# A change to a kernel

A Trainium2 kernel in raw Bass. Each change is traced through the code before it is run; then its result is given, and at the end why.

## The inputs

From the reference program:

~~~python
kernel_name = 'mk_gnn_preln_d4_gnn_r32_91e867'
~~~

The reference program's inputs, by name, type and shape:

~~~text
x: float32 [3125, 96]
src: int32 [100000]
dst: int32 [100000]
edge_attr_32: float32 [100000, 32]
edge_attr_96: float32 [100000, 96]
L1_gnn_W1: float32 [96, 96]
L1_gnn_b1: float32 [96]
L1_gnn_W2: float32 [96, 96]
L1_gnn_b2: float32 [96]
L1_gnn_W3: float32 [96, 96]
L1_gnn_b3: float32 [96]
L2_gnn_W1: float32 [96, 96]
L2_gnn_b1: float32 [96]
L2_gnn_W2: float32 [96, 96]
L2_gnn_b2: float32 [96]
L3_gnn_mW1: float32 [128, 96]
L3_gnn_mb1: float32 [96]
L3_gnn_mW2: float32 [96, 96]
L3_gnn_mb2: float32 [96]
L3_gnn_gW1: float32 [128, 96]
L3_gnn_gb1: float32 [96]
L3_gnn_gW2: float32 [96, 1]
L3_gnn_gb2: float32 [1]
L3_gnn_uW1: float32 [192, 96]
L3_gnn_ub1: float32 [96]
L3_gnn_uW2: float32 [96, 96]
L3_gnn_ub2: float32 [96]
L3_gnn_ln_g: float32 [96]
L3_gnn_ln_b: float32 [96]
~~~

## The kernel

This version passes the check below. Parts that the changes do not touch are left out, as marked.

~~~python
import concourse.bass as bass
from concourse import mybir
from contextlib import ExitStack
N = 3125
D = 96
DE = 32
E = 100000
NP = 125
NT = N // NP
EP = 128
GT = 8
NG = 98
ET = NG * GT
SUB = 4
NPAIR = ET // 2
CW = N + 3
BANK = 512
HOPS = 10
ALPHA = 0.1
BETA = 0.9
THETA = BETA ** HOPS + ALPHA * sum(BETA ** i for i in range(HOPS))
LIFT = 64.0
EPS = 1e-5
LOADS = 25
FAR = 8192.0
SPAN = 64
RING = 7
LAG = 2
KEPT = 6
SLOTS = 3
STEPS = 8191
WIN = 20
NW = -(-N // WIN)
WB = 4
WG = 12
ROUND = 12582912.0
WROW = 28
PAIRS = 65535
GROUPS = [(m, min(4, NT - m)) for m in range(0, NT, 4)]
CHUNKS = [(0, 8), (8, 16), (16, 22), (22, 25)]
# ... lines 41 to 44 left out
ALU = mybir.AluOpType
ACT = mybir.ActivationFunctionType
AX = mybir.AxisListType.X
def spread(ap, n):
    return ap.unsqueeze(2).to_broadcast([ap.shape[0], ap.shape[1], n])
def within(nc, value, most):
    return nc.s_assert_within(value, 0, most, skip_runtime_bounds_check_because=
                              "the tables that the bounds are read from hold it in this range for any edges")
class Chain:
    def __init__(self, engine, sem):
        self.engine, self.sem, self.count = engine, sem, 0
    def __call__(self, instruction):
        self.count += 1
        instruction.then_inc(self.sem, 1)
        self.engine.wait_ge(self.sem, self.count)
def inverse_root(nc, link, act_in, act_out, dve, value, root, inv, tmp, nth):
    dve.sem_inc(act_in, 1)
    dve.wait_ge(act_out, nth)
    link(nc.vector.reciprocal(inv, root))
# ... lines 64 to 67 left out
def normalize_relu(nc, link, act_in, act_out, dve, x, h, square, s, nth, relu=True):
    mean, var, root, inv, tmp = (s[:, i, :] for i in range(5))
    link(nc.vector.reduce_sum(mean, x, AX))
    link(nc.vector.tensor_scalar(mean, mean, 1.0 / D, None, ALU.mult))
    link(nc.vector.tensor_tensor(h, x, spread(mean, D), ALU.subtract))
    link(nc.vector.tensor_tensor(square, h, h, ALU.mult))
    link(nc.vector.reduce_sum(var, square, AX))
    link(nc.vector.tensor_scalar(var, var, 1.0 / D, EPS, ALU.mult, ALU.add))
    inverse_root(nc, link, act_in, act_out, dve, var, root, inv, tmp, nth)
    if relu:
        link(nc.vector.scalar_tensor_tensor(out=h, in0=h, scalar=0.0, in1=spread(inv, D),
                                            op0=ALU.max, op1=ALU.mult))
    else:
        link(nc.vector.tensor_tensor(h, h, spread(inv, D), ALU.mult))
class Memory:
    def __init__(self, nc, ctx, stage):
        self.nc, self.ctx, self.stage = nc, ctx, stage
    def sb(self, name, shape, dt):
        return self.ctx.enter_context(self.nc.sbuf_tensor(f"{self.stage}_{name}", shape, dt))
    def ps(self, name, shape, dt):
        return self.ctx.enter_context(self.nc.psum_tensor(f"{self.stage}_{name}", shape, dt))
    def sem(self, name):
        return self.ctx.enter_context(self.nc.semaphore(f"{self.stage}_{name}"))
def count_edges(nc, g, x, src, dst, dst_groups):
    with ExitStack() as ctx:
# ... lines 93 to 116 left out
        before = low[:, 2600:2728]
# ... lines 118 to 128 left out
        sums = m.ps("sums", [128, WB, BANK], F32)
# ... lines 130 to 133 left out
        root_asked = m.sem("root_asked"); root_done = m.sem("root_done")
        parts = m.sem("parts"); turned = m.sem("turned"); spans = m.sem("spans"); rows = m.sem("rows")
        tables = m.sem("tables"); placed = m.sem("placed"); degrees = m.sem("degrees")
        ready = [m.sem(f"ready{i}") for i in range(2)]
# ... lines 138 to 142 left out
        def slot_parts(of, at):
            slot = within(nc, of.snap(at), BANK)
            return slot, [hot[i][:, bass.ds(slot, WIN * NT)] for i in range(2)], near[:, bass.ds(slot, 256)]
        def windows(of, i, n=WG, lows=False):
            row = wins[0:1, bass.ds(i * WROW, n + 1 + n if lows else n + 1)]
            _, got = nc.values_load_multi_w_load_instructions(
                row, engines=[of], min_val=0, max_val=NW * NPAIR,
                skip_runtime_bounds_check_because="the table is made on the chip from the numbers of pairs")
            return [v & PAIRS for v in got[0:n + 1]], got[n + 1:]
        @block.sync
        def _(sp):
            sp.dma_start(groups_i, dst_groups).then_inc(loaded, 16)
            sp.dma_start(src_i, src).then_inc(loaded, 16)
            sp.dma_start(dst_i, dst).then_inc(loaded, 16)
            sp.dma_start(g["x"][:, :, :], x.rearrange("(t p) d -> p t d", p=NP)).then_inc(loaded, 16)
        @block.gpsimd
        def _(pool):
            nc.gpsimd.iota(first, [[WIN, NW]], base=0, channel_multiplier=0,
                           allow_small_or_imprecise_dtypes=True).then_inc(made, 1)
            nc.gpsimd.iota(last, [[WIN, NW]], base=WIN - 1, channel_multiplier=0,
                           allow_small_or_imprecise_dtypes=True).then_inc(made, 1)
            nc.gpsimd.iota(tile_no, [[1, GT]], base=0, channel_multiplier=GT,
                           allow_small_or_imprecise_dtypes=True).then_inc(made, 1)
            nc.gpsimd.memset(ident[:, :], 0.0).then_inc(placed, 1)
            nc.gpsimd.memset(before, 1.0).then_inc(placed, 1)
            nc.gpsimd.memset(starts, 1.0).then_inc(placed, 1)
            nc.gpsimd.memset(starts_far, 1.0).then_inc(placed, 1)
            nc.gpsimd.memset(zeros, 0.0).then_inc(made, 1)
            pool.wait_ge(placed, 4)
            nc.gpsimd.affine_select(out=ident[:, :], in_=ident[:, :], compare_op=ALU.not_equal, fill=1.0,
                                    base=0, pattern=[[-1, 128]], channel_multiplier=1).then_inc(made, 1)
            nc.gpsimd.affine_select(out=before, in_=before, compare_op=ALU.is_gt, fill=0.0,
                                    base=0, pattern=[[1, 128]], channel_multiplier=-1).then_inc(made, 1)
            nc.gpsimd.affine_select(out=starts, in_=starts, compare_op=ALU.is_gt, fill=0.0,
                                    base=0, pattern=[[1, NW + 1]], channel_multiplier=-1).then_inc(made, 1)
            nc.gpsimd.affine_select(out=starts_far, in_=starts_far, compare_op=ALU.is_gt, fill=0.0,
                                    base=-128, pattern=[[1, NW + 1]], channel_multiplier=-1).then_inc(made, 1)
            nc.gpsimd.iota(start_at[:, :], [[-WIN * NT, NW]], base=0, channel_multiplier=0,
                           allow_small_or_imprecise_dtypes=True).then_inc(made, 1)
            nc.gpsimd.iota(iota, [[1, WIN * NT]], base=0, channel_multiplier=0,
                           allow_small_or_imprecise_dtypes=True).then_inc(made, 1)
            nc.gpsimd.iota(pairs2, [[1, 128], [0, 2]], base=0, channel_multiplier=0,
                           allow_small_or_imprecise_dtypes=True).then_inc(made, 1)
        @block.scalar
        def _(act):
            def empty(w, b, wide, end):
                act.wait_ge(used, end + 2)
                to = g["counts"][0:NP, :].rearrange("p (h w) -> p h w", w=CW)[:, :, bass.ds(w * WIN, wide)]
                got = sums[0:NP, b, 0:WIN * NT].rearrange("p (t h) -> p h t", h=NT)[:, :, 0:wide]
                nc.scalar.activation(to, got, ACT.Copy).then_inc(emptied[b], 1)
            act.wait_ge(tables, 1)
            with act.Fori(0, NW // WG) as i:
                bounds, _ = windows(mybir.EngineType.Activation, i)
                for j in range(WG):
                    empty(i * WG + j, j % WB, WIN, bounds[j + 1])
            bounds, _ = windows(mybir.EngineType.Activation, NW // WG, NW % WG)
            for j in range(NW % WG):
                w = NW - NW % WG + j
                empty(w, j % WB, min(WIN, N - w * WIN), bounds[j + 1])
            act.wait_ge(root_asked, 1)
            nc.scalar.activation(g["s"][:, 2, :], g["s"][:, 1, :], ACT.Sqrt).then_inc(root_done, 1)
        @block.vector
        def _(dve):
# ... lines 206 to 245 left out
            for a, (w0, n) in enumerate(part_w):
# ... lines 247 to 255 left out
                link(nc.vector.tensor_scalar(row[:, 1:2], row[:, 1:2], ROUND, -ROUND, ALU.add, ALU.add))
            dve.sem_inc(spans, 1)
            dve.wait_ge(rows, 1)
            table = wins[:, :].rearrange("a (w k) -> a w k", k=WROW)
            whole, left = NW // WG, NW % WG
# ... lines 261 to 310 left out
        def _(pe):
            pe.sem_inc(used, 2)
            for b in range(WB):
                pe.sem_inc(emptied[b], 1)
            pe.wait_ge(made, 11)
            pe.wait_ge(parts, 1)
# ... lines 317 to 321 left out
            pe.wait_ge(spans, 1)
            def row(to, column, matrix, start=True, stop=True):
                return nc.tensor.matmul(to, column, matrix, start=start, stop=stop)
            far = part_w[1][1]
            row(wins_ps[0:1, 0:NW + 1], span[:, 0, 1:2], starts, stop=False)
# ... lines 327 to 329 left out
            row(steps_ps[0:1, 0:NG + 1], strides, before[0:NG, 0:NG + 1])
            row(steps_ps[0:1, 128:128 + NG], lowest, ident[0:NG, 0:NG]).then_inc(rows, 1)
            pe.wait_ge(tables, 1)
            at, upto, turn = (pe.alloc_register(k) for k in ("at", "upto", "turn"))
# ... lines 334 to 365 left out
def power_iterations(nc, g):
    with ExitStack() as ctx:
# ... lines 368 to 376 left out
        sums = m.ps("sums", [128, 8, BANK], F32)
# ... lines 378 to 381 left out
        block = ctx.enter_context(nc.Block())
        ngr = len(GROUPS)
        @block.scalar
        def _(act):
            def square_root(nth):
                act.wait_ge(root_asked, nth)
                nc.scalar.activation(s[:, 2, :], s[:, 1, :], ACT.Sqrt).then_inc(root_done, 1)
            def highs(seen, to):
                for q, (m0, n) in enumerate(GROUPS):
                    act.wait_ge(value, seen + (q + 1))
                    nc.scalar.activation(half[to][:, m0:m0 + n, 0:D], t[:, m0:m0 + n, :],
                                         ACT.Copy).then_inc(high, 1)
            square_root(1)
            highs(0, 0)
            square_root(2)
            with act.Fori(0, HOPS // 2) as i:
                highs(i * (2 * ngr) + ngr, 1)
                highs(i * (2 * ngr) + 2 * ngr, 0)
            square_root(3)
        @block.vector
        def _(dve):
            link = Chain(dve, chain)
            nc.vector.memset(ones[:, :], 1.0).then_inc(set_up, 1)
            var, root, inv, tmp = (s[:, i, :] for i in range(1, 5))
            link(nc.vector.tensor_scalar(degin[:, :], indeg[:, :], 1.0, None, ALU.max))
            link(nc.vector.tensor_copy(var, degin[:, :]))
            inverse_root(nc, link, root_asked, root_done, dve, var, root, inv, tmp, 1)
            link(nc.vector.tensor_copy(rc[:, :], inv))
            link(nc.vector.tensor_scalar(tmp, rc[:, :], LIFT, None, ALU.mult))
            seen = 0
            for m0, n in GROUPS:
                nc.vector.tensor_tensor(t[:, m0:m0 + n, :], h[:, m0:m0 + n, :], spread(tmp[:, m0:m0 + n], D),
                                        ALU.mult).then_inc(value, 1)
            for q, (m0, n) in enumerate(GROUPS):
                dve.wait_ge(high, q + 1)
                nc.vector.tensor_tensor(half[0][:, m0:m0 + n, D:2 * D], t[:, m0:m0 + n, :],
                                        half[0][:, m0:m0 + n, 0:D], ALU.subtract).then_inc(split, 1)
            link(nc.vector.tensor_scalar(h[:, :, :], t[:, :, :], ALPHA, None, ALU.mult))
            dve.wait_ge(degrees, 1)
            link(nc.vector.tensor_copy(outdeg[:, :], sums[0:NP, 7, 0:NT]))
            link(nc.vector.tensor_scalar(var, outdeg[:, :], 1.0, None, ALU.max))
            inverse_root(nc, link, root_asked, root_done, dve, var, root, inv, tmp, 2)
            link(nc.vector.tensor_tensor(gain[:, :], inv, rc[:, :], ALU.mult))
            link(nc.vector.tensor_scalar(gain[:, :], gain[:, :], BETA, None, ALU.mult))
            dve.sem_inc(drained, 2)
            dve.wait_ge(drained, 2)
            def hop(done, to):
                for q, (m0, n) in enumerate(GROUPS):
                    g0 = 4 * ((q + to + 1) % 2)
                    v = t[:, m0:m0 + n, :]
                    dve.wait_ge(summed, done + (q + 1))
                    both = sums[0:NP, g0:g0 + n, 0:2 * D].rearrange("p n (a d) -> p n d a", a=2)
                    nc.vector.reduce_sum(v, both, AX).then_inc(drained, 1)
                    dve.wait_ge(drained, done + (q + 3))
                    nc.vector.tensor_tensor(v, v, spread(gain[:, m0:m0 + n], D), ALU.mult).then_inc(scaled, 1)
                    dve.wait_ge(scaled, done + (q + 1))
                    nc.vector.tensor_tensor(v, v, h[:, m0:m0 + n, :], ALU.add).then_inc(value, 1)
                    dve.wait_ge(high, done + (q + 1 + ngr))
                    nc.vector.tensor_tensor(half[to][:, m0:m0 + n, D:2 * D], v, half[to][:, m0:m0 + n, 0:D],
                                            ALU.subtract).then_inc(split, 1)
            with dve.Fori(0, HOPS // 2) as i:
                hop(i * (2 * ngr), 1)
                hop(i * (2 * ngr) + ngr, 0)
            link(nc.vector.tensor_tensor(tmp, degin[:, :], rc[:, :], ALU.mult))
            link(nc.vector.tensor_scalar(tmp, tmp, 1.0 / (THETA * LIFT), None, ALU.mult))
            link(nc.vector.tensor_tensor(t[:, :, :], t[:, :, :], spread(tmp, D), ALU.mult))
            link(nc.vector.tensor_tensor(x[:, :, :], x[:, :, :], t[:, :, :], ALU.add))
            normalize_relu(nc, link, root_asked, root_done, dve, x[:, :, :], h[:, :, :], t[:, :, :], s, 3)
        @block.tensor
        def _(pe):
            pe.wait_ge(set_up, 1)
            for m0 in range(NT):
                for k in range(NT):
                    last = nc.tensor.matmul(sums[:, 7, m0:m0 + 1], counts[0:NP, k * CW + m0 * NP:k * CW + m0 * NP + 128],
                                            ones[:, :], start=(k == 0), stop=(k == NT - 1))
            last.then_inc(degrees, 1)
            def hop(done, frm):
                for q, (m0, n) in enumerate(GROUPS):
                    g0 = 4 * ((q + frm) % 2)
                    pe.wait_ge(drained, done + (q + 1))
                    for i in range(n):
                        for k in range(NT):
                            if q == 0 and i == 0 and k % 4 == 0:
                                pe.wait_ge(split, done + (k // 4 + 1))
                            at = k * CW + (m0 + i) * NP
                            last = nc.tensor.matmul(sums[:, g0 + i, 0:2 * D], counts[0:NP, at:at + 128],
                                                    half[frm][:, k, :], start=(k == 0), stop=(k == NT - 1))
                    last.then_inc(summed, 1)
            with pe.Fori(0, HOPS // 2) as i:
                hop(i * (2 * ngr), 0)
                hop(i * (2 * ngr) + ngr, 1)
def transpose_counts(nc, g, stage):
    with ExitStack() as ctx:
# ... lines 475 to 484 left out
        def _(dve):
            nc.vector.tensor_copy(ident[:, :], g["ident"][0:NP, 0:NP]).then_inc(made, 1)
            for c, (a, b, n) in enumerate(chunks):
                dve.wait_ge(full, c + 1)
                got = near[0:NP, c % 4, 0:512].rearrange("p (n w) -> p n w", w=128)[:, 0:n, 0:NP]
                if a is None:
                    for i in range(n):
                        last = nc.vector.tensor_copy(counts[:, b + i, (b + i) * NP:(b + i + 1) * NP], got[:, i, :])
                else:
                    last = nc.vector.tensor_copy(counts[:, b:b + n, a * NP:(a + 1) * NP], got)
                last.then_inc(near_out, 1)
        @block.scalar
        def _(act):
            for c, (a, b, n) in enumerate(chunks):
                if a is not None:
                    act.wait_ge(full, c + 1)
                    got = far[0:NP, c % 4, 0:512].rearrange("p (n w) -> p n w", w=128)[:, 0:n, 0:NP]
                    to = counts[:, a, b * NP:(b + n) * NP].rearrange("p (n w) -> p n w", w=NP)
                    nc.scalar.activation(to, got, ACT.Copy).then_inc(far_out, 1)
        @block.tensor
        def _(pe):
            pe.wait_ge(made, 1)
            for c, (a, b, n) in enumerate(chunks):
                if c >= 4:
                    pe.wait_ge(near_out, c - 3)
                    pe.wait_ge(far_out, c - 3 if chunks[c - 4][0] is not None else far_chunks)
                if a is not None:
                    far_chunks = c + 1
                for i in range(n):
                    at = 128 * i
                    if a is None:
                        last = nc.tensor.transpose(near[0:NP, c % 4, at:at + NP],
                                                   counts[:, b + i, (b + i) * NP:(b + i + 1) * NP], ident[:, :])
                    else:
                        nc.tensor.transpose(near[0:NP, c % 4, at:at + NP],
                                            counts[:, a, (b + i) * NP:(b + i + 1) * NP], ident[:, :])
                        last = nc.tensor.transpose(far[0:NP, c % 4, at:at + NP],
                                                   counts[:, b + i, a * NP:(a + 1) * NP], ident[:, :])
                last.then_inc(full, 1)
def convolutions(nc, g, weights, biases):
    with ExitStack() as ctx:
        m = Memory(nc, ctx, "conv")
        counts, x, h, t, s, indeg = (g[k] for k in ("counts", "x", "h", "t", "s", "indeg"))
        parts = g["work"][0:NP, 0:NT * 3 * D].bitcast(BF16).rearrange("p (t d) -> p t d", t=NT)
        hT = g["work"][0:D, NT * 3 * D:NT * 3 * D + 2000].bitcast(F32).rearrange("p (i w) -> p i w", i=2)
        w_sb = m.sb("w", [D, 3, D], F32)
        b_sb = m.sb("b", [NP, 3, D], F32)
        sums = m.ps("sums", [128, 8, BANK], F32)
        loaded = m.sem("loaded"); chain = m.sem("chain")
        root_asked = m.sem("root_asked"); root_done = m.sem("root_done")
        turned = m.sem("turned"); turned_out = m.sem("turned_out"); mixed = m.sem("mixed")
        value = m.sem("value"); first = m.sem("first"); rest = m.sem("rest"); second = m.sem("second")
        split = m.sem("split"); summed = m.sem("summed"); drained = m.sem("drained"); passed = m.sem("passed")
        ngr = len(GROUPS)
        block = ctx.enter_context(nc.Block())
        @block.sync
        def _(sp):
            for i in range(3):
                sp.dma_start(w_sb[:, i, :], weights[i]).then_inc(loaded, 16)
                sp.dma_start(b_sb[:, i, :], biases[i].unsqueeze(0).to_broadcast([NP, D])).then_inc(loaded, 16)
        @block.scalar
        def _(act):
            def split_parts(k, m0, n):
                act.wait_ge(value, k + 1)
                nc.scalar.activation(parts[:, m0:m0 + n, 0:D], t[:, m0:m0 + n, :], ACT.Copy).then_inc(first, 1)
                act.wait_ge(rest, k + 1)
                nc.scalar.activation(parts[:, m0:m0 + n, D:2 * D], h[:, m0:m0 + n, :], ACT.Copy).then_inc(second, 1)
            act.wait_ge(root_asked, 1)
            nc.scalar.activation(s[:, 2, :], s[:, 1, :], ACT.Sqrt).then_inc(root_done, 1)
            for c in range(3):
                for q, (m0, n) in enumerate(GROUPS):
                    k = c * ngr + q
                    act.wait_ge(turned, k + 1)
                    nc.scalar.activation(hT[:, q % 2, 0:n * NP].rearrange("p (n w) -> p n w", w=NP),
                                         sums[0:D, q % 2, 0:n * 128].rearrange("p (n w) -> p n w", w=128)[:, :, 0:NP],
                                         ACT.Copy).then_inc(turned_out, 1)
                    if q >= 1:
                        split_parts(k - 1, *GROUPS[q - 1])
                split_parts((c + 1) * ngr - 1, *GROUPS[-1])
            act.wait_ge(root_asked, 2)
            nc.scalar.activation(s[:, 2, :], s[:, 1, :], ACT.Sqrt).then_inc(root_done, 1)
        @block.vector
        def _(dve):
            link = Chain(dve, chain)
            var, root, dinv, tmp = (s[:, i, :] for i in range(1, 5))
            link(nc.vector.tensor_scalar(var, indeg[:, :], 1.0, None, ALU.add))
            inverse_root(nc, link, root_asked, root_done, dve, var, root, dinv, tmp, 1)
            dve.wait_ge(loaded, 96)
            for c in range(3):
                for q, (m0, n) in enumerate(GROUPS):
                    k = c * ngr + q
                    dve.wait_ge(mixed, k + 1)
                    got = sums[0:NP, 2 + q % 2, 0:n * 128].rearrange("p (n w) -> p n w", w=128)[:, :, 0:D]
                    nc.vector.tensor_tensor(t[:, m0:m0 + n, :], got, spread(dinv[:, m0:m0 + n], D),
                                            ALU.mult).then_inc(value, 1)
                    dve.wait_ge(first, k + 1)
                    nc.vector.tensor_tensor(h[:, m0:m0 + n, :], t[:, m0:m0 + n, :], parts[:, m0:m0 + n, 0:D],
                                            ALU.subtract).then_inc(rest, 1)
                    dve.wait_ge(second, k + 1)
                    nc.vector.tensor_tensor(parts[:, m0:m0 + n, 2 * D:3 * D], h[:, m0:m0 + n, :],
                                            parts[:, m0:m0 + n, D:2 * D], ALU.subtract).then_inc(split, 1)
                for q, (m0, n) in enumerate(GROUPS):
                    k = c * ngr + q
                    v = h[:, m0:m0 + n, :]
                    dve.wait_ge(summed, k + 1)
                    three = sums[0:NP, 4 * (q % 2):4 * (q % 2) + n, 0:3 * D].rearrange("p n (a d) -> p n d a", a=3)
                    nc.vector.reduce_sum(v, three, AX).then_inc(drained, 1)
                    dve.wait_ge(drained, k + 1)
                    link(nc.vector.tensor_tensor(v, v, t[:, m0:m0 + n, :], ALU.add))
                    link(nc.vector.tensor_tensor(v, v, spread(dinv[:, m0:m0 + n], D), ALU.mult))
                    link(nc.vector.tensor_tensor(v, v, b_sb[:, c, :].unsqueeze(1).to_broadcast([NP, n, D]), ALU.add))
                    if c < 2:
                        nc.vector.tensor_scalar(v, v, 0.0, None, ALU.max).then_inc(passed, 1)
            link(nc.vector.tensor_tensor(x[:, :, :], x[:, :, :], h[:, :, :], ALU.add))
            normalize_relu(nc, link, root_asked, root_done, dve, x[:, :, :], h[:, :, :], t[:, :, :], s, 2)
        @block.tensor
        def _(pe):
            pe.wait_ge(loaded, 96)
            for c in range(3):
                def mix(q):
                    k = c * ngr + q
                    pe.wait_ge(turned_out, k + 1)
                    if q >= 2:
                        pe.wait_ge(value, k - 1)
                    for i in range(GROUPS[q][1]):
                        last = nc.tensor.matmul(sums[0:NP, 2 + q % 2, i * 128:i * 128 + D],
                                                hT[:, q % 2, i * NP:(i + 1) * NP], w_sb[:, c, :],
                                                start=True, stop=True)
                    last.then_inc(mixed, 1)
                if c:
                    pe.wait_ge(drained, c * ngr)
                for q, (m0, n) in enumerate(GROUPS):
                    k = c * ngr + q
                    if c:
                        pe.wait_ge(passed, (c - 1) * ngr + q + 1)
                    if q >= 2:
                        pe.wait_ge(turned_out, k - 1)
                    for i in range(n):
                        last = nc.tensor.transpose(sums[0:D, q % 2, i * 128:i * 128 + NP], h[:, m0 + i, :],
                                                   g["ident"][0:NP, 0:NP])
                    last.then_inc(turned, 1)
                    if q >= 1:
                        mix(q - 1)
                mix(ngr - 1)
                for q, (m0, n) in enumerate(GROUPS):
                    k = c * ngr + q
                    if q >= 2:
                        pe.wait_ge(drained, k - 1)
                    if q == 0:
                        pe.wait_ge(value, (c + 1) * ngr)
                    for i in range(n):
                        for j in range(NT):
                            if q == 0 and i == 0 and j % 4 == 0:
                                pe.wait_ge(split, c * ngr + j // 4 + 1)
                            at = j * CW + (m0 + i) * NP
                            last = nc.tensor.matmul(sums[:, 4 * (q % 2) + i, 0:3 * D], counts[0:NP, at:at + 128],
                                                    parts[:, j, :], start=(j == 0), stop=(j == NT - 1))
                    last.then_inc(summed, 1)
def group_steps(nc, g, of, group):
    _, (begin, end, base) = nc.values_load_multi_w_load_instructions(
        g["steps"][0:1, group * 4:group * 4 + 3], engines=[of], min_val=0, max_val=NG * (N // SPAN + 1),
        skip_runtime_bounds_check_because="the table is made on the chip from node numbers up to N")
    return begin & STEPS, end & STEPS, base
def message_layer(nc, g, src, dst, edges, w1, b1, w2, b2):
    with ExitStack() as ctx:
        m = Memory(nc, ctx, "msg")
        x, h, s = g["x"], g["h"], g["s"]
        table = nc.dram_tensor("h_rows", [N, D], F32, kind="Internal").ap()
        src_i = m.sb("src_i", [EP, ET], I32)
        dst_i = m.sb("dst_i", [EP, ET], I32)
        dst_f = m.sb("dst_f", [EP, ET], F32)
        iota = m.sb("iota", [EP, N + SPAN], F32)
        rows = m.sb("rows", [EP, RING, GT, D], F32)
        edge = m.sb("edge", [EP, RING, GT, D], F32)
        onehot = m.sb("onehot", [EP, GT, SPAN], F32)
        aggT = m.sb("aggT", [D, N + SPAN], F32)
        t = m.sb("t", [NP, NT, D], F32)
        w1_sb = m.sb("w1", [D, D], F32)
        w2_sb = m.sb("w2", [D, D], F32)
        b1_sb = m.sb("b1", [D, 1], F32)
        b2_sb = m.sb("b2", [NP, D], F32)
        hid = m.sb("hid", [D, 2, 4 * NP], F32)
        sums = m.ps("sums", [128, 8, BANK], F32)
        stored = m.sem("stored"); loaded = m.sem("loaded"); made = m.sem("made"); chain = m.sem("chain")
        turned = m.sem("turned"); turned_out = m.sem("turned_out")
        rows_ready = [m.sem(f"rows_ready{r}") for r in range(RING)]
        edge_ready = [m.sem(f"edge_ready{r}") for r in range(RING)]
        added = m.sem("added"); sent = m.sem("sent"); group_done = m.sem("group_done")
        onehot_ready = m.sem("onehot_ready"); step_summed = m.sem("step_summed"); step_added = m.sem("step_added")
        hidden = m.sem("hidden"); hidden_out = m.sem("hidden_out")
        mixed = m.sem("mixed"); mixed_out = m.sem("mixed_out")
        root_asked = m.sem("root_asked"); root_done = m.sem("root_done")
        block = ctx.enter_context(nc.Block())
        @block.sync
        def _(sp):
            sp.dma_start(table.rearrange("(t p) d -> p t d", p=NP), h[:, :, :]).then_inc(stored, 16)
            sp.dma_start(src_i[:, :], src).then_inc(loaded, 16)
            sp.dma_start(dst_i[:, :], dst).then_inc(loaded, 16)
            sp.dma_start(w1_sb[:, :], w1).then_inc(loaded, 16)
            sp.dma_start(w2_sb[:, :], w2).then_inc(loaded, 16)
            sp.dma_start(b1_sb[:, :], b1.unsqueeze(1)).then_inc(loaded, 16)
            sp.dma_start(b2_sb[:, :], b2.unsqueeze(0).to_broadcast([NP, D])).then_inc(loaded, 16)
            for group in range(NG):
                r = group % RING
                sp.wait_ge(added, group + 1)
                sp.dma_start(edge[:, r, :, :].rearrange("p k d -> p (k d)"),
                             edges[group, :, :]).then_inc(edge_ready[r], 16)
        @block.gpsimd
        def _(pool):
            nc.gpsimd.iota(iota[:, :], [[1, N + SPAN]], base=0, channel_multiplier=0,
                           allow_small_or_imprecise_dtypes=True).then_inc(made, 1)
            nc.gpsimd.memset(aggT[:, N:N + SPAN], 0.0).then_inc(made, 1)
            pool.wait_ge(loaded, 96)
            pool.wait_ge(stored, 16)
            for group in range(NG):
                r = group % RING
                pool.wait_ge(group_done, group + 1)
                for k in range(GT):
                    at = group * GT + k
                    nc.gpsimd.indirect_dma_start(
                        out=rows[:, r, k, :], out_offset=None, in_=table,
                        in_offset=bass.IndirectOffsetOnAxis(ap=src_i[:, at:at + 1], axis=0),
                    ).then_inc(rows_ready[r], 16)
        @block.scalar
        def _(act):
            for q, (m0, n) in enumerate(GROUPS):
                act.wait_ge(turned, q + 1)
                nc.scalar.activation(aggT[:, m0 * NP:(m0 + n) * NP].rearrange("p (n w) -> p n w", w=NP),
                                     sums[0:D, 4 + q % 2, 0:n * 128].rearrange("p (n w) -> p n w", w=128)[:, :, 0:NP],
                                     ACT.Copy).then_inc(turned_out, 1)
            for group in range(NG):
                r = group % RING
                act.wait_ge(added, group + 1 + RING)
                nc.scalar.activation(rows[:, r, :, :], rows[:, r, :, :], ACT.Relu).then_inc(sent, 1)
            act.wait_ge(loaded, 96)
            for q, (m0, n) in enumerate(GROUPS):
                act.wait_ge(hidden, q + 1)
                if q >= 2:
                    act.wait_ge(mixed, q - 1)
                nc.scalar.activation(hid[:, q % 2, 0:n * NP], sums[0:D, 2 + q % 2, 0:n * NP], ACT.Relu,
                                     bias=b1_sb[:, 0:1]).then_inc(hidden_out, 1)
            act.wait_ge(root_asked, 1)
            nc.scalar.activation(s[:, 2, :], s[:, 1, :], ACT.Sqrt).then_inc(root_done, 1)
        @block.vector
        def _(dve):
            link = Chain(dve, chain)
            dve.wait_ge(loaded, 96)
            dve.wait_ge(made, 2)
            link(nc.vector.tensor_copy(dst_f[:, :], dst_i[:, :]))
            dve.wait_ge(turned_out, len(GROUPS))
            def add_edges(group):
                turn, r = divmod(group, RING)
                dve.wait_ge(edge_ready[r], 16 * (turn + 1))
                dve.wait_ge(rows_ready[r], 16 * GT * (turn + 1))
                nc.vector.tensor_tensor(rows[:, r, :, :], rows[:, r, :, :], edge[:, r, :, :],
                                        ALU.add).then_inc(added, 1)
            def sum_messages(group):
                begin, end, base = group_steps(nc, g, mybir.EngineType.DVE, group)
                with dve.Fori(begin, end) as step:
                    at = within(nc, base + (step - begin) * SPAN, N)
                    nodes = iota[:, bass.ds(at, SPAN)].unsqueeze(1).to_broadcast([EP, GT, SPAN])
                    targets = dst_f[:, group * GT:(group + 1) * GT].unsqueeze(2).to_broadcast([EP, GT, SPAN])
                    nc.vector.tensor_tensor(onehot[:, :, :], nodes, targets, ALU.is_equal).then_inc(onehot_ready, 1)
                    to = aggT[:, bass.ds(at, SPAN)]
                    dve.wait_ge(step_added, step + 1)
                    dve.wait_ge(step_summed, step + 1)
                    nc.vector.tensor_tensor(to, to, sums[0:D, 0, 0:SPAN], ALU.add).then_inc(step_added, 1)
                dve.sem_inc(group_done, 1)
            for group in range(NG):
                add_edges(group)
                sum_messages(group)
            for q, (m0, n) in enumerate(GROUPS):
                v = t[:, m0:m0 + n, :]
                dve.wait_ge(mixed, q + 1)
                got = sums[0:NP, 4 + q % 2, 0:n * 128].rearrange("p (n w) -> p n w", w=128)[:, :, 0:D]
                nc.vector.tensor_tensor(v, got, b2_sb[:, :].unsqueeze(1).to_broadcast([NP, n, D]),
                                        ALU.add).then_inc(mixed_out, 1)
                dve.wait_ge(mixed_out, q + 1)
                link(nc.vector.scalar_tensor_tensor(out=v, in0=v, scalar=0.0, in1=h[:, m0:m0 + n, :],
                                                    op0=ALU.max, op1=ALU.add))
                link(nc.vector.tensor_tensor(x[:, m0:m0 + n, :], x[:, m0:m0 + n, :], v, ALU.add))
            normalize_relu(nc, link, root_asked, root_done, dve, x[:, :, :], h[:, :, :], t[:, :, :], s, 1)
        @block.tensor
        def _(pe):
            pe.sem_inc(added, RING)
            pe.sem_inc(group_done, RING)
            pe.sem_inc(step_added, 1)
            for q, (m0, n) in enumerate(GROUPS):
                if q >= 2:
                    pe.wait_ge(turned_out, q - 1)
                for i in range(n):
                    last = nc.tensor.transpose(sums[0:D, 4 + q % 2, i * 128:i * 128 + NP], h[:, m0 + i, :],
                                               g["ident"][0:NP, 0:NP])
                last.then_inc(turned, 1)
            for group in range(NG):
                begin, end, _ = group_steps(nc, g, mybir.EngineType.PE, group)
                pe.wait_ge(sent, group + 1)
                with pe.Fori(begin, end) as step:
                    pe.wait_ge(step_added, step + 1)
                    pe.wait_ge(onehot_ready, step + 1)
                    for k in range(GT):
                        last = nc.tensor.matmul(sums[0:D, 0, 0:SPAN], rows[:, group % RING, k, :], onehot[:, k, :],
                                                start=(k == 0), stop=(k == GT - 1))
                    last.then_inc(step_summed, 1)
            pe.wait_ge(group_done, NG + RING)
            for q, (m0, n) in enumerate(GROUPS):
                if q >= 2:
                    pe.wait_ge(hidden_out, q - 1)
                nc.tensor.matmul(sums[0:D, 2 + q % 2, 0:n * NP], w1_sb[:, :], aggT[:, m0 * NP:(m0 + n) * NP],
                                 start=True, stop=True).then_inc(hidden, 1)
                pe.wait_ge(hidden_out, q + 1)
                if q >= 2:
                    pe.wait_ge(mixed_out, q - 1)
                for i in range(n):
                    last = nc.tensor.matmul(sums[0:NP, 4 + q % 2, i * 128:i * 128 + D],
                                            hid[:, q % 2, i * NP:(i + 1) * NP], w2_sb[:, :], start=True, stop=True)
                last.then_inc(mixed, 1)
def gated_layer(nc, g, src, dst, edges_T, mw1, mb1, mw2, mb2, gw1, gb1, gw2, gb2, uw1, ub1, uw2, ub2, ln_g, ln_b, out):
    with ExitStack() as ctx:
        m = Memory(nc, ctx, "gate")
        x, h, s = g["x"], g["h"], g["s"]
        src_i = m.sb("src_i", [EP, ET], I32)
        dst_i = m.sb("dst_i", [EP, ET], I32)
        dst_f = m.sb("dst_f", [EP, ET], F32)
        iota = m.sb("iota", [EP, N + SPAN], F32)
        rows = m.sb("rows", [EP, RING, GT, 2 * D], F32)
        onehot = m.sb("onehot", [EP, LAG, GT, SPAN], F32)
        table = nc.dram_tensor("first_rows", [N, 2 * D], F32, kind="Internal").ap()
        edge = m.sb("edge", [4 * DE, SLOTS, 2, EP], F32)
        passed = m.sb("passed", [EP, KEPT, GT, D + 1], F32)
        gated = m.sb("gated", [EP, 2, GT, D], F32)
        gate = m.sb("gate", [EP, 3, GT], F32)
        aggT = m.sb("aggT", [D + 1, N + SPAN], F32)
        first = m.sb("first", [NP, 2, 4, 2 * D], F32)
        hT = m.sb("hT", [D, N], F32)
        wh = m.sb("wh", [D, 2 * D], F32)
        we = m.sb("we", [4 * DE, 4 * 2 * D], F32)
        b1_sb = m.sb("b1", [NP, 2 * D], F32)
        gw2_sb = m.sb("gw2", [EP, D], F32)
        gb2_sb = m.sb("gb2", [EP, 1], F32)
        mw2_sb = m.sb("mw2", [D + 1, D], F32)
        uh = m.sb("uh", [D, D], F32)
        ua = m.sb("ua", [D, D], F32)
        ub1_sb = m.sb("ub1", [D, 1], F32)
        uw2_sb = m.sb("uw2", [D, D], F32)
        ub2_sb = m.sb("ub2", [NP, D], F32)
        scale_sb = m.sb("scale", [NP, D], F32)
        shift_sb = m.sb("shift", [NP, D], F32)
        mw2T = m.sb("mw2T", [D, D + 1], F32)
        joint = m.sb("joint", [D + 1, D], F32)
        hid = m.sb("hid", [D, 2, 4 * NP], F32)
        t = m.sb("t", [NP, NT, D], F32)
        sums = m.ps("sums", [128, 8, BANK], F32)
        total = [sums[0:D + 1, b, 0:SPAN] for b in (6, 7)]
        stored = m.sem("stored"); loaded = m.sem("loaded"); made = m.sem("made"); chain = m.sem("chain")
        hT_ready = m.sem("hT_ready"); hT_out = m.sem("hT_out")
        first_ready = m.sem("first_ready"); first_out = m.sem("first_out")
        first_stored = [m.sem(f"first_stored{i}") for i in range(2)]
        rows_ready = [m.sem(f"rows_ready{r}") for r in range(RING)]
        edge_ready = [m.sem(f"edge_ready{r}") for r in range(SLOTS)]
        cleared = m.sem("cleared")
        edge_mixed = m.sem("edge_mixed"); added = m.sem("added"); rows_used = m.sem("rows_used")
        gate_in = m.sem("gate_in"); weighed = m.sem("weighed"); gate_sum = m.sem("gate_sum")
        gate_out = m.sem("gate_out"); group_done = m.sem("group_done")
        onehot_made = m.sem("onehot_made"); onehot_ready = m.sem("onehot_ready")
        step_summed = m.sem("step_summed"); step_added = m.sem("step_added"); all_summed = m.sem("all_summed")
        joined = m.sem("joined"); joined_out = m.sem("joined_out"); biased = m.sem("biased")
        hidden = m.sem("hidden"); mixed = m.sem("mixed")
        hidden_out = m.sem("hidden_out"); mixed_out = m.sem("mixed_out")
        root_asked = m.sem("root_asked"); root_done = m.sem("root_done"); written = m.sem("written")
        block = ctx.enter_context(nc.Block())
        @block.sync
        def _(sp):
            row = lambda v, n: v.unsqueeze(0).to_broadcast([n, v.shape[0]])
            loads = [(src_i[:, :], src), (dst_i[:, :], dst),
                     (wh[:, 0:D], mw1[0:D, :]), (wh[:, D:2 * D], gw1[0:D, :]),
                     (b1_sb[:, 0:D], row(mb1, NP)), (b1_sb[:, D:2 * D], row(gb1, NP)),
                     (gw2_sb[:, :], row(gw2.rearrange("d a -> (d a)"), EP)), (gb2_sb[:, :], row(gb2, EP)),
                     (mw2_sb[0:D, :], mw2), (mw2_sb[D:D + 1, :], row(mb2, 1)),
                     (uh[:, :], uw1[0:D, :]), (ua[:, :], uw1[D:2 * D, :]), (ub1_sb[:, :], ub1.unsqueeze(1)),
                     (uw2_sb[:, :], uw2), (ub2_sb[:, :], row(ub2, NP)),
                     (scale_sb[:, :], row(ln_g, NP)), (shift_sb[:, :], row(ln_b, NP))]
            for to, frm in loads:
                sp.dma_start(to, frm).then_inc(loaded, 16)
            assert len(loads) + 8 == LOADS
            sp.wait_ge(cleared, 1)
            for k in range(4):
                at = 2 * D * k
                sp.dma_start(we[DE * k:DE * (k + 1), at:at + D], mw1[D:D + DE, :]).then_inc(loaded, 16)
                sp.dma_start(we[DE * k:DE * (k + 1), at + D:at + 2 * D], gw1[D:D + DE, :]).then_inc(loaded, 16)
            def load_edges(group):
                to = edge[:, group % SLOTS, :, :].rearrange("p h e -> p (h e)")
                sp.dma_start(to, edges_T[group, :, :]).then_inc(edge_ready[group % SLOTS], 16)
            for group in range(SLOTS):
                load_edges(group)
            tiles = table.rearrange("(t p) d -> p t d", p=NP)
            for q, (m0, n) in enumerate(GROUPS):
                sp.wait_ge(first_out, q + 1)
                sp.dma_start(tiles[:, m0:m0 + n, :], first[:, q % 2, 0:n, :]).then_inc(first_stored[q % 2], 16)
            for group in range(SLOTS, NG):
                sp.wait_ge(edge_mixed, group - SLOTS + 1)
                load_edges(group)
            for i, (m0, m1) in enumerate(CHUNKS):
                sp.wait_ge(written, i + 1)
                sp.dma_start(out.rearrange("(t p) d -> p t d", p=NP)[:, m0:m1, :], x[:, m0:m1, :]).then_inc(stored, 16)
            sp.wait_ge(stored, 16 * len(CHUNKS))
        @block.gpsimd
        def _(pool):
            nc.gpsimd.memset(we[:, :], 0.0).then_inc(cleared, 1)
            nc.gpsimd.iota(iota[:, :], [[1, N + SPAN]], base=0, channel_multiplier=0,
                           allow_small_or_imprecise_dtypes=True).then_inc(made, 1)
            nc.gpsimd.memset(aggT[:, :], 0.0).then_inc(made, 1)
            nc.gpsimd.memset(passed[:, :, :, D:D + 1], 1.0).then_inc(made, 1)
            pool.wait_ge(loaded, 16 * LOADS)
            for i in range(2):
                pool.wait_ge(first_stored[i], 16 * ((len(GROUPS) + 1 - i) // 2))
            for group in range(NG):
                r = group % RING
                if group >= RING:
                    pool.wait_ge(rows_used, group - RING + 1)
                for k in range(GT):
                    at = group * GT + k
                    nc.gpsimd.indirect_dma_start(
                        out=rows[:, r, k, :], out_offset=None, in_=table,
                        in_offset=bass.IndirectOffsetOnAxis(ap=src_i[:, at:at + 1], axis=0),
                    ).then_inc(rows_ready[r], 16)
            wide = [NP, NT, D]
            nc.gpsimd.tensor_tensor(t[:, :, :], h[:, :, :], ub2_sb[:, :].unsqueeze(1).to_broadcast(wide),
                                    ALU.add).then_inc(biased, 1)
            nc.gpsimd.tensor_tensor(x[:, :, :], x[:, :, :], shift_sb[:, :].unsqueeze(1).to_broadcast(wide),
                                    ALU.add).then_inc(biased, 1)
        @block.scalar
        def _(act):
            act.wait_ge(joined, 1)
            nc.scalar.activation(mw2T[:, :], sums[0:D, 6, 0:D + 1], ACT.Copy).then_inc(joined_out, 1)
            act.wait_ge(joined, 2)
            nc.scalar.activation(joint[:, :], sums[0:D + 1, 7, 0:D], ACT.Copy).then_inc(joined_out, 1)
            for q, (m0, n) in enumerate(GROUPS):
                act.wait_ge(hT_ready, q + 1)
                nc.scalar.activation(hT[:, m0 * NP:(m0 + n) * NP].rearrange("p (n w) -> p n w", w=NP),
                                     sums[0:D, q % 2, 0:n * 128].rearrange("p (n w) -> p n w", w=128)[:, :, 0:NP],
                                     ACT.Copy).then_inc(hT_out, 1)
            def activate(group):
                r = rows[:, group % RING, :, :]
                act.wait_ge(added, group + 1)
                if group >= 2:
                    act.wait_ge(gate_sum, group - 1)
                nc.scalar.activation(gated[:, group % 2, :, :], r[:, :, D:2 * D], ACT.Gelu).then_inc(gate_in, 1)
                if group >= KEPT:
                    act.wait_ge(group_done, group - KEPT + LAG + 1)
                nc.scalar.activation(passed[:, group % KEPT, :, 0:D], r[:, :, 0:D], ACT.Gelu).then_inc(rows_used, 1)
            def open_gates(group):
                act.wait_ge(gate_sum, group + 1)
                nc.scalar.activation(gate[:, group % 3, :], gate[:, group % 3, :], ACT.Tanh, scale=0.5,
                                     bias=gb2_sb[:, 0:1]).then_inc(gate_out, 1)
            for turn in range(NG + 1):
                if turn < NG:
                    activate(turn)
                if turn:
                    open_gates(turn - 1)
            for q, (m0, n) in enumerate(GROUPS):
                act.wait_ge(hidden, q + 1)
                if q >= 2:
                    act.wait_ge(mixed, q - 1)
                nc.scalar.activation(hid[:, q % 2, 0:n * NP], sums[0:D, q % 2, 0:n * NP], ACT.Gelu,
                                     bias=ub1_sb[:, 0:1]).then_inc(hidden_out, 1)
            act.wait_ge(root_asked, 1)
            nc.scalar.activation(s[:, 2, :], s[:, 1, :], ACT.Sqrt).then_inc(root_done, 1)
        @block.vector
        def _(dve):
# ... lines 955 to 967 left out
            def add_edges(group):
                turn, r = divmod(group, RING)
                dve.wait_ge(rows_ready[r], 16 * GT * (turn + 1))
                dve.wait_ge(edge_mixed, group + 1)
                to = rows[:, r, :, :].rearrange("p k d -> p (k d)")
                b = 3 * (group % 2)
                products = sums[:, b:b + 3, :].rearrange("p b w -> p (b w)")
                nc.vector.tensor_tensor(to, to, products, ALU.add).then_inc(added, 1)
            def sum_gates(group):
                values = gated[:, group % 2, :, :]
# ... lines 978 to 982 left out
            def add_total(slot, nth):
                to = aggT[:, bass.ds(within(nc, dve.snap(stretch[slot]), N), SPAN)]
                upto = dve.snap(due[slot])
                dve.wait_ge(step_added, nth)
                dve.wait_ge(step_summed, upto)
                nc.vector.scalar_tensor_tensor(out=to, in0=total[slot], scalar=0.5, in1=to,
                                               op0=ALU.mult, op1=ALU.add).then_inc(step_added, 1)
            def make_onehots(group):
# ... lines 991 to 993 left out
                with dve.Fori(begin, end) as step:
# ... lines 995 to 1004 left out
                    nc.vector.scalar_tensor_tensor(out=hot, in0=open_by, scalar=1.0, in1=hot,
                                                   op0=ALU.add, op1=ALU.mult).then_inc(onehot_ready, 1)
                dve.sem_inc(group_done, 1)
                return end
            stretch = [dve.alloc_register(f"stretch{i}") for i in range(LAG)]
# ... lines 1010 to 1024 left out
            dve.wait_ge(step_added, steps + (1 + LAG))
            dve.sem_inc(all_summed, 1)
            dve.wait_ge(biased, 2)
            square = rows[0:NP, 0:2, :, :].rearrange("p r k d -> p (r k d)")[:, 0:NT * D].rearrange(
                "p (t d) -> p t d", d=D)
            total_of, var, root, inv, tmp = (s[:, i, :] for i in range(5))
# ... lines 1031 to 1049 left out
        def _(pe):
            pe.sem_inc(step_summed, 1)
            pe.sem_inc(step_added, 1)
            pe.wait_ge(loaded, 16 * LOADS)
            nc.tensor.transpose(sums[0:D, 6, 0:D + 1], mw2_sb[:, :], g["ident"][0:D + 1, 0:D + 1]).then_inc(joined, 1)
# ... lines 1055 to 1065 left out
            for q, (m0, n) in enumerate(GROUPS):
# ... lines 1067 to 1072 left out
                if q:
                    first_rows(q - 1)
            first_rows(len(GROUPS) - 1)
            pe.wait_ge(first_out, len(GROUPS))
            def mix_edges(group):
                pe.wait_ge(edge_ready[group % SLOTS], 16 * (group // SLOTS + 1))
                if group >= 2:
                    pe.wait_ge(added, group - 1)
                b, wide, split = 3 * (group % 2), 4 * 2 * D, BANK // 2
                for half, bank, to, frm, end in ((0, b, 0, 0, BANK), (0, b + 1, 0, BANK, wide),
                                                 (1, b + 1, split, 0, split), (1, b + 2, 0, split, wide)):
                    last = nc.tensor.matmul(sums[:, bank, to:to + end - frm], edge[:, group % SLOTS, half, :],
                                            we[:, frm:end], start=True, stop=True)
                last.then_inc(edge_mixed, 1)
            def sum_messages(group):
                begin, end, _ = group_steps(nc, g, mybir.EngineType.PE, group)
                pe.wait_ge(rows_used, group + 1)
                with pe.Fori(begin, end) as step:
                    pe.wait_ge(step_added, step + 2)
                    pe.wait_ge(onehot_ready, step + 1)
                    for k in range(GT):
                        last = nc.tensor.matmul(total[group % LAG], passed[:, group % KEPT, k, :],
                                                onehot[:, group % LAG, k, :],
                                                start=(k == 0), stop=(k == GT - 1))
                    last.then_inc(step_summed, 1)
# ... lines 1098 to 1114 left out
            for q, (m0, n) in enumerate(GROUPS):
                if q + 1 < len(GROUPS):
                    hide(q + 1)
                pe.wait_ge(hidden_out, q + 1)
# ... lines 1119 to 1124 left out
def build(nc, x, src, dst, dst_groups, weights, biases, edges_96, edges_32, l2, l3, out, probe=None):
    with ExitStack() as ctx:
# ... lines 1127 to 1133 left out
        with ExitStack() as dense:
# ... lines 1135 to 1141 left out
            with nc.sbuf_tensor("dense_t", [NP, NT, D], F32) as t:
# ... lines 1143 to 1156 left out
def kernel(**inputs):
# ... lines 1158 to 1160 left out
    def padded(a, fill):
        a = np.asarray(a)
        return np.concatenate([a, np.full((NG * GT * EP - E,) + a.shape[1:], fill, a.dtype)])
# ... lines 1164 to 1177 left out
    t = {name: nc.dram_tensor(name, a.shape, mybir.dt.from_np(a.dtype), kind="ExternalInput").ap()
         for name, a in arrays.items()}
    out = nc.dram_tensor("out", (N, D), F32, kind="ExternalOutput").ap()
# ... lines 1181 to 1185 left out
~~~

## The check

Each version is built for the chip and then run in the instruction-level simulator with its race detector on. The run must end, and the outputs must be finite and agree with the reference within bounds. A version can fail by a data race, a semaphore race, a deadlock, NaN or inf, wrong values, a read of memory that it has not written, or a refusal by the build. The simulator fills memory that was never written with NaN and refuses most reads of bytes that still belong to an earlier tile.

## Change 1, to the kernel above

~~~diff
--- before.py
+++ after.py
@@ -665,11 +665,12 @@
         b2_sb = m.sb("b2", [NP, D], F32)
         hid = m.sb("hid", [D, 2, 4 * NP], F32)
         sums = m.ps("sums", [128, 8, BANK], F32)
+        feature = sums[:, 2:8, :].rearrange("p (a b) w -> p a (b w)", b=2)[:, :, 0:GT * D]
         stored = m.sem("stored"); loaded = m.sem("loaded"); made = m.sem("made"); chain = m.sem("chain")
         turned = m.sem("turned"); turned_out = m.sem("turned_out")
         rows_ready = [m.sem(f"rows_ready{r}") for r in range(RING)]
         edge_ready = [m.sem(f"edge_ready{r}") for r in range(RING)]
-        added = m.sem("added"); sent = m.sem("sent"); group_done = m.sem("group_done")
+        added = m.sem("added"); edge_sent = m.sem("edge_sent"); sent = m.sem("sent"); group_done = m.sem("group_done")
         onehot_ready = m.sem("onehot_ready"); step_summed = m.sem("step_summed"); step_added = m.sem("step_added")
         hidden = m.sem("hidden"); hidden_out = m.sem("hidden_out")
         mixed = m.sem("mixed"); mixed_out = m.sem("mixed_out")
@@ -686,7 +687,8 @@
             sp.dma_start(b2_sb[:, :], b2.unsqueeze(0).to_broadcast([NP, D])).then_inc(loaded, 16)
             for group in range(NG):
                 r = group % RING
-                sp.wait_ge(added, group + 1)
+                if group >= RING:
+                    sp.wait_ge(edge_sent, group - RING + 1)
                 sp.dma_start(edge[:, r, :, :].rearrange("p k d -> p (k d)"),
                              edges[group, :, :]).then_inc(edge_ready[r], 16)
         @block.gpsimd
@@ -712,9 +714,20 @@
                 nc.scalar.activation(aggT[:, m0 * NP:(m0 + n) * NP].rearrange("p (n w) -> p n w", w=NP),
                                      sums[0:D, 4 + q % 2, 0:n * 128].rearrange("p (n w) -> p n w", w=128)[:, :, 0:NP],
                                      ACT.Copy).then_inc(turned_out, 1)
+            def send_edges(group):
+                turn, r = divmod(group, RING)
+                act.wait_ge(edge_ready[r], 16 * (turn + 1))
+                if group >= 3:
+                    act.wait_ge(added, group - 2)
+                nc.scalar.activation(feature[:, group % 3, :], edge[:, r, :, :].rearrange("p k d -> p (k d)"),
+                                     ACT.Copy).then_inc(edge_sent, 1)
+            for group in range(2):
+                send_edges(group)
             for group in range(NG):
                 r = group % RING
-                act.wait_ge(added, group + 1 + RING)
+                if group + 2 < NG:
+                    send_edges(group + 2)
+                act.wait_ge(added, group + 1)
                 nc.scalar.activation(rows[:, r, :, :], rows[:, r, :, :], ACT.Relu).then_inc(sent, 1)
             act.wait_ge(loaded, 96)
             for q, (m0, n) in enumerate(GROUPS):
@@ -734,10 +747,10 @@
             dve.wait_ge(turned_out, len(GROUPS))
             def add_edges(group):
                 turn, r = divmod(group, RING)
-                dve.wait_ge(edge_ready[r], 16 * (turn + 1))
+                dve.wait_ge(edge_sent, group + 1)
                 dve.wait_ge(rows_ready[r], 16 * GT * (turn + 1))
-                nc.vector.tensor_tensor(rows[:, r, :, :], rows[:, r, :, :], edge[:, r, :, :],
-                                        ALU.add).then_inc(added, 1)
+                to = rows[:, r, :, :].rearrange("p k d -> p (k d)")
+                nc.vector.tensor_tensor(to, to, feature[:, group % 3, :], ALU.add).then_inc(added, 1)
             def sum_messages(group):
                 begin, end, base = group_steps(nc, g, mybir.EngineType.DVE, group)
                 with dve.Fori(begin, end) as step:
@@ -766,7 +779,6 @@
             normalize_relu(nc, link, root_asked, root_done, dve, x[:, :, :], h[:, :, :], t[:, :, :], s, 1)
         @block.tensor
         def _(pe):
-            pe.sem_inc(added, RING)
             pe.sem_inc(group_done, RING)
             pe.sem_inc(step_added, 1)
             for q, (m0, n) in enumerate(GROUPS):
~~~

### Trace

1. Hunks, in order.
   - H1: a view `feature` of `sums` banks 2 to 7, in three slots of 768 fp32. A new semaphore `edge_sent`.
   - H2: sync's refill of `edge[:, r]` waits on `edge_sent` from group 7 on, instead of on `added`.
   - H3: ScalarE gains `send_edges`, which copies `edge` to `feature[:, group % 3]`. It is called for groups 0 and 1 up front, then two ahead. The Relu wait on `added` drops RING.
   - H4: VectorE's `add_edges` waits `edge_sent` instead of `edge_ready`, and adds `feature` from PSUM instead of `edge`.
   - H5: `pe.sem_inc(added, RING)` is removed.

2. Shape of `feature`. `sums[:, 2:8, :]` is [128, 6, 512]. Grouping with b=2 gives [128, 3, 1024], cut to GT*D = 8*96 = 768. Slot 0 is bank 2 and half of bank 3, slot 1 is banks 4/5, slot 2 is banks 6/7. The source `edge[:, r, :, :]` flattened is [128, 768], and `to` is the same. The shapes match and bank 8 is never touched.

3. Legality. ScalarE reads SBUF and writes fp32 to PSUM; the 4-byte write rule holds. VectorE's add has one PSUM input (`feature`) and one SBUF input, within the limit of one PSUM tensor. Does a run over two banks break a rule? The one-bank limit is stated for a matmul output. The unchanged `products` in the gated layer reads three banks in one VectorE add. The Trainium skill says that one instruction may read several banks. The addresses are contiguous within the 16 KiB partition, so the access stays inside the tensor. A small uncertainty remains about the builder.

4. H2, refill of `edge`. Groups 0 to 6 load at once into seven distinct slots, with no earlier reader in this stage. Group 7 writes slot 0 after `edge_sent` >= 1, raised on completion of the copy that read slot 0. Group 50 writes slot 1 after `edge_sent` >= 44, group 43 being the former user. Group 97 (slot 6) needs 91, group 90 the former user. Does VectorE still read `edge`? Its only read was replaced by `feature[:, group % 3, :]`, so the ScalarE copy is the only reader.

5. Semaphore `edge_ready[r]`. Could two loads fill one count? Load 7 on `edge_ready[0]` is issued after `edge_sent` 1, which follows ScalarE's own wait for 16. So 32 can be reached only by the second load. Each slot semaphore has one load in flight.

6. Slot reuse in `feature`. Group 2: no wait, first use of slot 2. Group 3: waits `added` >= 1, so the add of group 0 has read slot 0. Group 50: waits 48, so add 47 has finished, and 47 % 3 = 50 % 3 = 2. Group 97: waits 95, so add 94 is done, slot 1. With H5 gone, `added` starts at 0 and gains one per completed add. If RING had stayed, these waits would be hollow; `pe.sem_inc(added, RING)` is in fact removed. All other users of `added` are the Relu wait `added, group + 1` and VectorE's increment.

7. VectorE's read of the slot. `edge_sent` >= group+1 is met only by completed copies, issued in group order on one engine. The value cannot be reached early, since each copy contributes one. The `rows_ready[r]` wait stays at 128 per turn. PSUM is written before it is read.

8. Deadlock question. ScalarE before the loop needs `edge_ready[0]` and `[1]`, which sync gives without waiting. Loop group 0: `send_edges(2)`, then `added` >= 1; VectorE has `edge_sent` 3 and the gather for group 0, whose `group_done` >= 1 is met by PE's seven increments. Then Relu, `sent` 1, PE's matmuls, VectorE's step, `group_done` 8. Loop group 1: `send_edges(3)` needs `added` >= 1, already there. Group 50: `send_edges(52)` needs `added` >= 50 (adds to 49), and load 52 needs `edge_sent` 46; both lie behind. Group 96 and 97 skip the send; the last Relu needs `added` 98. Add 50 needs `edge_sent` 51, issued two turns earlier. No cycle forms.

9. Relu versus the add. Relu on `rows[:, r]` follows `added` >= group+1, same threshold as 8+group with seven preloaded. PE waits `sent` >= group+1. The gather into slot r for group+7 waits `group_done` >= group+8, after PE's sums of that group, unchanged. Do all groups have a step? The table's construction is left out, but this relation is unchanged by the diff.

10. Banks at the start. Transposes fill banks 4/5; ScalarE waits `turned` 7 before its last copy, so all transposes are complete before `send_edges(1)` writes 4/5. ScalarE's own reads of bank 5 (q=5) and bank 4 (q=6) precede that write with no semaphore between. Is that write-after-read safe? ScalarE's queue is strict FIFO, and the copy of group 0 lies between. The stale-data warning in the Trainium skill's VectorE page concerns read-after-write, and there one intervening VectorE op removed it. The order is therefore by engine queue; this is the least guarded access.

11. Banks in the middle. PE writes bank 0 and VectorE reads bank 0, as before. ScalarE writes slot (g+2)%3. VectorE may be reading slot g%3. With add g-1 complete, no add on slot (g+2)%3 = (g-1)%3 is pending. The banks of the three slots are disjoint, so no PSUM collision arises.

12. Banks at the end. PE's hidden matmuls write banks 2/3 and the mixes 4/5. Slot 0's last user is group 96 and slot 1's is group 97. `dve.sem_inc(group_done, 1)` alone is no completion signal, but PE waited `sent` >= 98, which needs Relu 97, which needs `added` >= 98. All feature reads and copies have finished. The matmuls use start=True, so ScalarE data there is overwritten. ScalarE reads banks 2/3 after `hidden`.

13. Values and space. The Copy moves fp32 to fp32 and the sum is the same. SBUF does not grow, PSUM already held eight banks, and one semaphore is added to about 34 in this stage.

14. Weighing. No ordering hole, cycle or illegal operand appears in the printed lines. The riskiest new access is the write of banks 4/5 by `send_edges(1)` after ScalarE's own reads; `act.wait_ge(turned, q + 1)` closes it against PE and ScalarE's FIFO order against itself. The slot reuse is closed by `act.wait_ge(added, group - 2)`. The version is expected to pass.

Verdict before the run: it passes the check (chance of passing: 88 in 100).

### Result

The version failed with a data race.

~~~text
RaceCondition: Single-core race (core 0)
WRITE(msg_sums) without proper synchronization with prior op READ(msg_sums) which is Activation instruction #478, but this WRITE is only synchronized with Activation instructions through #476.
Prior Instruction I-12536 : ACT Activation wait:S[msg_turned]>=7 out=[dt.float32@msg_aggT_set+3000:[[3189, 96], [1, 125]]] in=[dt.float32@msg_sums_set+2048:[[4096, 96], [1, 125]], 0, 1, 0] func=ActivationFunctionType.Copy  update:S[msg_turned_out]++1
Current Instruction I-12540 : ACT Activation wait:S[msg_edge_ready1]>=16 out=[dt.float32@msg_sums_set+2048:[[4096, 128], [1, 768]]] in=[dt.float32@msg_edge_set+768:[[5376, 128], [1, 768]], 0, 1, 0] func=ActivationFunctionType.Copy  update:S[msg_edge_sent]++1
~~~

## Trying a fix

Step 10 found it but trusted FIFO order. #478 (q=6) reads bank 4, offset 2048; I-12540 is `send_edges(1)`, writing banks 4/5. PE's q=6 wait, `turned_out` >= 5, orders only copies through q=4, #476. ScalarE must await all seven; #477 on bank 5 likewise.

~~~diff
--- before.py
+++ after.py
@@ -722,4 +722,5 @@
                 nc.scalar.activation(feature[:, group % 3, :], edge[:, r, :, :].rearrange("p k d -> p (k d)"),
                                      ACT.Copy).then_inc(edge_sent, 1)
+            act.wait_ge(turned_out, len(GROUPS))
             for group in range(2):
                 send_edges(group)
~~~

`turned_out` reaches 7 only when all seven ScalarE copies have completed, so both reads of banks 4 and 5 end before either slot is written. All seven are issued before the wait and need nothing behind it, so no cycle arises. Later slot reuse is held by `added`, and the final matmuls by `sent` and `group_done`. The remaining risk is a fault further on, in the group loop, that this one hid. Chance of passing: 91 in 100.

The patched version passed the check.

The run confirms that the added wait cures the reported overlap and that no second fault stops the check; the patched version was not run on a chip. The wait also holds `send_edges(0)`, whose banks 2/3 no transpose Copy reads. Placed before `send_edges(1)` alone it would suffice by the code. The rest of the change stands. The printed lines show no other place to mend.

## Why change 1 failed

The deciding rule, from the message, is that to this race detector issue order on ScalarE does not order a write after a read of the same bytes; a wait or an explicit drain must prove the read complete. Before the change ScalarE wrote no PSUM in this stage. The next writer of banks 4/5 was PE with its mixes, behind `group_done`, which VectorE raised only after its own wait for all seven Copies.

On a chip, not run, harm is not expected. The ScalarE queue is strict FIFO, back-to-back ACTIVATEs overlap by about 93 ns, and the 768-element copy of group 0, about 826 ns, lies between. The skill pages' timings are no stated guarantee.

The trace in hindsight. Step 10 named the pair and closed it wrongly: "The order is therefore by engine queue". It assumed that the checker accepts FIFO issue as completion for a write after a read. It also borrowed an intervening-op observation made for VectorE read-after-write.

The printed code pointed the other way. `Chain` waits after each of its instructions on the same engine. VectorE's wait for `turned_out, len(GROUPS)` before its group loop is a cross-engine one and shows nothing about queue order; the patched version gives ScalarE a wait for the same count.

Step 14 repeated the false closure. Step 13's "about 34" semaphores is off: the stage had 32, and 33 with `edge_sent`.

To carry over. When a change makes a compute instruction of an engine write bytes that a compute instruction of the same engine read before, count which of those reads a semaphore wait or an explicit drain on that engine proves complete, directly or through another engine's wait; for such a write after a read this race detector does not accept queue order, even with an instruction in between.
